# A change to a kernel

A Trainium2 kernel in raw Bass. Each change is traced through the code before it is run; then its result is given, and at the end why.

## The inputs

From the reference program:

~~~python
kernel_name = 'mk_adaln_ffn_d2_seqx_r4_a1afc7'
~~~

The reference program's inputs, by name, type and shape:

~~~text
x: float32 [32, 64, 1024]
cond_128: float32 [32, 128]
fside_S_0: float32 [64]
L0_cond_weight: float32 [64, 16, 9]
L0_cond_c_weight: float32 [64, 128]
L0_ffn_weight: float32 [1024, 1024]
L0_ffn_bias: float32 [1024]
L0_ffn_lora_A: float32 [3, 16, 1024]
L0_ffn_lora_B: float32 [3, 1024, 16]
L0_ffn_lora_start_indices: int32 [4]
L1_cond_W0: float32 [128, 128]
L1_cond_b0: float32 [128]
L1_cond_W1: float32 [128, 128]
L1_cond_b1: float32 [128]
L1_cond_W2: float32 [128, 8]
L1_cond_b2: float32 [8]
L1_cond_weight: float32 [8, 64, 64, 1]
L1_cond_bias_k: float32 [8, 64]
L1_ffn_A: float32 [64, 16, 1024]
L1_ffn_B: float32 [64, 1024, 16]
L1_ffn_Wr: float32 [64, 1024]
~~~

## The kernel

This version passes the check below. Parts that the changes do not touch are left out, as marked.

~~~python
from contextlib import ExitStack
import concourse.bass as bass
from concourse import mybir
# ... lines 4 to 9 stand in the diff
P = 128
NB, C, L = 32, 64, 1024
GROUPS = 4
GB = NB // GROUPS
NT = GB * C // P
TOK = NT * P
CG, CI, TAPS = 4, 16, 9
PH = 8
Q = L // PH
NCH = L // P
HALF = 512
KR_E, RANK, TOPK = 64, 16, 16
LORA = 3 * 16
FIRST = (("ident", 128), ("cond", 32), ("c_weight", 64), ("fside", 1), ("frow", 64), ("b0", 1), ("b1", 1), ("w2", 8), ("b2", 8))
LATER = (("mix_b", 64), ("batch_row", 32), ("adapter", 1), ("one", 1), ("mix_w", 512))
LORA_LO = 64
LORA_M = LORA_LO + LORA
# ... lines 27 to 45 left out
def adaln_ffn_kernel(nc, conv_x, x, taps, pieces, first_consts, hidden_w, later_consts, lora_a, lora_b,
                     starts, wr, expand, spread, out):
    with ExitStack() as ctx:
        def sb(name, shape, dt=F32):
            return ctx.enter_context(nc.sbuf_tensor(name, shape, dt))
        def sem(name):
            return ctx.enter_context(nc.semaphore(name))
# ... lines 53 to 55 left out
        x1 = sb("x1", [P, NT, L])
# ... lines 57 to 62 left out
        partial = sb("partial", [P, 2, HALF])
        toep = sb("toep", [P, CG, 2, P])
        ones = sb("ones", [P, P])
        cond_bc = sb("cond_bc", [P, GB, C])
        mixb_bc = sb("mixb_bc", [P, GB, C])
        agg = sb("agg", [P, NT, C])
# ... lines 69 to 76 stand in the diff
        lora_s2 = sb("lora_s2", [P, TOK], F32R)
        lora_mask = sb("lora_mask", [P, NB])
        top = sb("top", [P, NT, 16])
        left = sb("left", [P, 2, NT, KR_E])
        expd = sb("expd", [P, NT, KR_E])
        gate = sb("gate", [P, NT, KR_E])
        stat = sb("stat", [P, 3, NT])
# ... lines 84 to 88 left out
        hid = sb("hid", [P, 2, NB])
        ctx_t = sb("ctx_t", [P, GB])
        biases = sb("biases", [NB, 2, C])
        att = sb("att", [NB, 3, KC])
        attstat = sb("attstat", [NB, 3])
        att_t = sb("att_t", [P, NB])
        att_pair = sb("att_pair", [P, NB // 2, KC])
        def columns(tile, names, name):
            at = 0
            for n, w in names:
                if n == name:
                    return tile[:, at:at + w]
                at += w
        ident, cond_t, cw_t, fs, frow, b0s, b1s, w2s, b2s = (columns(consts1, FIRST, n) for n, _ in FIRST)
# ... lines 103 to 108 stand in the diff
        w1s = gate[:, 2:4, :].rearrange("p t e -> p (t e)")
        hidden_stage = gate[:, :, :].rearrange("p t e -> p (t e)")
        att_diag = expd[:, :, :].rearrange("p t e -> p (t e)").rearrange("p (b k) -> p b k", k=KC)
        reached = left[:, 0, 0:2, :].rearrange("p t e -> p (t e)").rearrange("p (n b) -> p n b", b=NB)
        count = left[:, 0, 2, :].rearrange("p (n b) -> p n b", b=NB)
        lora_b_stage = x1[:, 1, :]
        diag = x1[0:C, 2, 0:GB * C].rearrange("p (b c) -> p b c", b=GB)
        banks = [ctx.enter_context(nc.psum_tensor(f"bank{i}", [P, HALF], F32)) for i in range(8)]
# ... lines 117 to 119 left out
        s_later = sem("s_later")
        s_starts = sem("s_starts")
        s_lora_a = sem("s_lora_a")
        s_lora_b = sem("s_lora_b")
        s_wr = sem("s_wr")
        s_ones = sem("s_ones")
# ... lines 126 to 129 left out
        s_p_att = sem("s_p_att")
# ... lines 131 to 136 left out
        s_const_hi = sem("s_const_hi")
# ... lines 138 to 140 left out
        s_adapter = sem("s_adapter")
        s_const_lo = sem("s_const_lo")
# ... lines 143 to 165 left out
        s_conv = sem("s_conv")
        s_lora_h = sem("s_lora_h")
# ... lines 168 to 173 stand in the diff
        s_mix = sem("s_mix")
        s_item = sem("s_item")
# ... lines 176 to 186 left out
        s_gate_hi = sem("s_gate_hi")
        s_gates_out = sem("s_gates_out")
# ... lines 189 to 194 stand in the diff
        def step_used(eng, g, n):
            if n < 14:
# ... lines 197 to 240 left out
        def _(sp):
            def load_raw(r, piece):
                sp.dma_start(raw[:, r % RAWS, :], pieces[piece]).then_inc(s_raw[r % RAWS], 16)
# ... lines 244 to 246 left out
            def load_x(g, th, h):
                cols = slice(h * HALF, (h + 1) * HALF)
# ... lines 249 to 254 left out
            def store(g, t, h, read):
                sp.wait_ge(s_o, g * 22 + read)
                cols = slice(h * HALF, (h + 1) * HALF)
# ... lines 258 to 265 left out
            def cond_bias(g):
                sp.wait_ge(s_item, g * ITEMS + CONV0 + GB)
# ... lines 268 to 270 left out
            def mix_bias(g):
                sp.wait_ge(s_item, g * ITEMS + MIX0 + NCH)
# ... lines 273 to 275 left out
            def first_raw(n):
                sp.dma_start(raw_first(n), pieces[n]).then_inc(s_raw[n % 3], 16)
            def load_weights(unit, i):
                piece = (0, 0, 16, 16)[unit] + (0, 4, 2, 6)[i] + unit % 2
                sp.dma_start(raw_weights(unit, i), pieces[piece]).then_inc(s_comb_in[i], 16)
            def keep_weights(unit, step):
                i = (0, 1, 3, 2)[step]
                at = (0, 0, 8, 8)[unit] + 2 * step + unit % 2
                sp.wait_ge(s_comb_lo, 4 * unit + step + 1)
                sp.dma_start(kept[at, 0], kept_hi(unit, i).bitcast(F32)).then_inc(s_comb[i], 16)
                sp.dma_start(kept[at, 1], kept_lo(unit, i).bitcast(F32)).then_inc(s_comb[i], 16)
# ... lines 287 to 294 left out
            sp.dma_start(hidden_stage, hidden_w).then_inc(s_hidden_w, 16)
# ... lines 296 to 299 left out
            sp.dma_start(starts_i[:, :], starts.to_broadcast([P, 4])).then_inc(s_starts, 16)
            first_raw(1)
            sp.dma_start(consts2[:, :], later_consts).then_inc(s_later, 16)
            sp.dma_start(lora_a_raw, lora_a).then_inc(s_lora_a, 16)
            first_raw(2)
            sp.dma_start(lora_b_stage, lora_b).then_inc(s_lora_b, 16)
            sp.dma_start(wr_raw, wr).then_inc(s_wr, 16)
            def first_group():
# ... lines 308 to 314 left out
                next_raw(4)
                sp.wait_ge(s_lo, CONV0 + GB)
# ... lines 317 to 323 stand in the diff
                    for th in range(2):
                        load_x(0, th, h)
                next_raw(6)
                next_raw(7)
                sp.wait_ge(s_out_ctx, 16)
# ... lines 329 to 333 left out
                for i in range(4):
                    sp.wait_ge(s_comb_in[i], 16)
# ... lines 336 to 351 left out
                for i in range(4):
                    sp.wait_ge(s_comb_in[i], 32)
# ... lines 354 to 379 left out
            def group(g, last):
# ... lines 381 to 421 left out
                if g == 1:
                    for i in range(4):
                        sp.wait_ge(s_comb[i], 32 * 4)
# ... lines 425 to 458 left out
            for i in range(4):
                sp.wait_ge(s_stored[i], 32 * GROUPS)
        @block.gpsimd
# ... lines 462 to 471 stand in the diff
                    nonlocal step
                    ins.then_inc(s_adapter, 1)
                    step += 1
                    if wait:
                        pool.wait_ge(s_adapter, step)
                pool.wait_ge(s_later, 16)
                pool.wait_ge(s_starts, 16)
                then(pool.tensor_copy(starts_f[:, :], starts_i[:, :]))
                for n in range(4):
                    then(pool.tensor_scalar(reached[:, n, :], brow, starts_f[:, n:n + 1], None, ALU.is_ge), n == 3)
                low, high, least = count[:, 0, :], count[:, 1, :], lora_mask[:, :]
                then(pool.tensor_scalar(low, reached[:, 0, :], -1.0, 2.0, ALU.mult, ALU.add))
                then(pool.tensor_tensor(low, low, reached[:, 1, :], ALU.mult))
                then(pool.tensor_tensor(low, low, reached[:, 0, :], ALU.add))
                then(pool.tensor_tensor(high, reached[:, 3, :], low, ALU.subtract), False)
                then(pool.tensor_scalar(least, reached[:, 2, :], 3.0, None, ALU.mult))
# ... lines 488 to 494 stand in the diff
                for k in range(KC):
                    weight = att_pair[:, at, k:k + 1].to_broadcast([P, NT, C])
                    matrix = mixw[:, k:k + 1, :].to_broadcast([P, NT, C])
                    if k == 0:
                        pool.tensor_tensor(agg[:, :, :], weight, matrix, ALU.mult).then_inc(s_agg, 1)
                    else:
                        pool.tensor_tensor(agg_part[:, :, :], weight, matrix, ALU.mult).then_inc(s_agg, 1)
                        pool.wait_ge(s_agg, step + 2 * k)
                        pool.tensor_tensor(agg[:, :, :], agg[:, :, :], agg_part[:, :, :], ALU.add).then_inc(s_agg, 1)
                        pool.wait_ge(s_agg, step + 2 * k + 1)
            def onto_diagonal():
                for b in range(2):
# ... lines 507 to 523 stand in the diff
            load_taps(act, 0)
            load_taps(act, 2)
            act.dma_start(consts1[:, :], first_consts).then_inc(s_first, 16)
            def split_raw(g, n):
                r = RAW_AT[n]
                raw_landed(act, g, r)
                act.activation(piece_hi[:, n % SLOTS, :], raw[:, r % RAWS, :], ACT.Copy).then_inc(s_piece_hi, 1)
            def split_hi(g, item, to, of):
                act.wait_ge(s_item, g * ITEMS + item + 1)
                act.activation(to, of, ACT.Copy).then_inc(s_hi, 1)
            def conv_hi(g, b):
                split_hi(g, CONV0 + b, u_conv(u_hi, b), u_conv(work, b))
            def sums_hi(g, at):
                for i, done in ((S1, 1), (S2, 3), (S4, 4), (S3, 4)):
                    act.wait_ge(s_sum, g * 8 - 8 + at + done)
                    of = (quarter(1, 1), quarter(0, 0), quarter(1, 0), quarter(0, 1))[i]
                    act.activation(sum_part(v_hi, i), of, ACT.Copy).then_inc(s_sum_hi, 1)
            def first_product(g, stage, to):
# ... lines 542 to 545 left out
                for s in range(2):
                    won(act, g, stage, 0, s)
# ... lines 548 to 556 stand in the diff
            def gates_exp(g):
                act.wait_ge(s_topk, 7 * g + 3)
                for t in range(NT):
                    act.activation(expd[:, t, :], left[:, 1, t, :], ACT.Exp,
                                   bias=stat[:, 0, t:t + 1]).then_inc(s_exp, 1)
            def gates_out(g, bank):
                act.wait_ge(s_gate_t, g + 1)
                act.activation(gate_t, banks[bank][0:KR_E, :], ACT.Copy).then_inc(s_gate_hi, 1)
                act.wait_ge(s_gate_hi, g + 1)
                act.dma_start(gates, gate_t).then_inc(s_gates_out, 16)
            def spread_gates(c):
                rows = gates[c * 8:(c + 1) * 8, None, :].to_broadcast([8, RANK, TOK])
                act.dma_start(gate_x[:, c % GATES, :], rows).then_inc(s_gate_x[c % GATES], 16)
# ... lines 570 to 573 left out
            def combined_hi(unit, step):
                i = (0, 1, 3, 2)[step]
                act.wait_ge(s_comb_sum, 4 * unit + step + 1)
                act.activation(kept_hi(unit, i), raw_weights(unit, i), ACT.Copy).then_inc(s_comb_hi, 1)
            def first_group():
                def hidden(n):
# ... lines 580 to 582 left out
                    act.activation(hid[:, n, :], banks[0][:, 0:NB], ACT.Gelu, bias=(b0s, b1s)[n]).then_inc(s_hid, 1)
                def spread_first():
                    act.wait_ge(s_p_ctx_bc, 1)
                    act.activation(cond_bc[:, :, :].rearrange("p b c -> p (b c)"), banks[1][:, :],
                                   ACT.Copy).then_inc(s_ctx_bc, 1)
                def biases_out(n, ready, step, done):
                    act.wait_ge(ready, step)
                    act.dma_start(spread[n:n + 1, :].rearrange("a (b c) -> (a b) c", c=C), biases[:, n, :]).then_inc(done, 16)
                def mix_bias():
                    act.wait_ge(s_out_mixb, 16)
                    act.dma_start(mixb_bc[:, :, :].rearrange("p b c -> p (b c)"),
                                  spread[1:2, 0:GB * C].to_broadcast([P, GB * C])).then_inc(s_mixb_bc, 16)
                def logits_exp():
                    act.wait_ge(s_att, 1)
# ... lines 597 to 608 stand in the diff
                    if n >= SLOTS:
                        piece_used(act, n - SLOTS)
                    act.activation(piece_hi[:, n % SLOTS, :], raw_first(n), ACT.Copy).then_inc(s_piece_hi, 1)
                hidden(0)
                spread_first()
                for b in range(GB):
# ... lines 615 to 621 left out
                    if b == 4:
                        split_first(1)
# ... lines 624 to 630 stand in the diff
                split_first(4)
# ... lines 632 to 637 stand in the diff
                    combined_hi(0, step)
                split_first(7)
# ... lines 640 to 681 left out
            def group(g, last):
# ... lines 683 to 688 left out
                        act.wait_ge(s_conv, g * GB + 1)
                        split_raw(g, 3)
# ... lines 691 to 696 stand in the diff
                next_split(15)
                for i, c in enumerate(CHUNKS):
# ... lines 699 to 731 left out
            first_group()
            for g in range(1, GROUPS):
# ... lines 734 to 740 stand in the diff
                dve.tensor_tensor(piece_lo[:, n % SLOTS, :], raw[:, r % RAWS, :],
                                  piece_hi[:, n % SLOTS, :].bitcast(F32), ALU.subtract).then_inc(s_piece_lo, 1)
            def split_lo(g, item, to, of, hi):
                dve.wait_ge(s_hi, g * ITEMS + item + 1)
                dve.tensor_tensor(to, of, hi, ALU.subtract).then_inc(s_lo, 1)
            def conv_item(b, bank):
                bias = cond_bc[:, b:b + 1, :].rearrange("p a (g o) -> p (a g) o", g=CG)
                dve.tensor_tensor(u_conv(work, b),
                                  banks[bank][:, :].rearrange("p (g j o) -> p g j o", g=CG, j=PH),
                                  bias[:, :, None, :].to_broadcast([P, CG, PH, CI]), ALU.add).then_inc(s_item, 1)
            def conv_lo(g, b):
                split_lo(g, CONV0 + b, u_conv(u_lo, b), u_conv(work, b), u_conv(u_hi, b).bitcast(F32))
            def masked(g, bank):
                dve.wait_ge(s_lora_h, g + 1)
                mask = lora_mask[0:LORA_M, bass.ds(g * GB, GB)]
                dve.tensor_tensor(lora_h[0:LORA_M, :].rearrange("p (b c) -> p b c", b=GB),
# ... lines 757 to 766 stand in the diff
            def add_partial(bank, s, done):
                dve.tensor_tensor(partial[:, s, :], partial[:, s, :], banks[bank][:, :], ALU.add).then_inc(done, 1)
            def mix_item(g, i, c, bank):
                dve.wait_ge(s_mix, g * NCH + i + 1)
                dve.tensor_tensor(work[:, c, :], banks[bank][:, :], mixb_bc[:, :, :].rearrange("p b c -> p (b c)"),
                                  ALU.add).then_inc(s_item, 1)
            def mix_lo(g, i, c):
                split_lo(g, MIX0 + i, v_lo[:, c, :], work[:, c, :], v_hi[:, c, :].bitcast(F32))
            def choose(g, bank):
                dve.wait_ge(s_score_n, g + 1)
                scores = left[:, 1, :, :]
                dve.tensor_reduce(scores.rearrange("p t e -> p (t e)"),
                                  banks[bank][:, :].rearrange("p (t a e) -> p t e a", t=NT, a=2), AX_X,
                                  ALU.add).then_inc(s_topk, 1)
# ... lines 781 to 786 left out
                dve.tensor_scalar(stat[:, 0, :], top[:, :, 0:1].rearrange("p t a -> p (t a)"), -1.0, None,
                                  ALU.mult).then_inc(s_topk, 1)
# ... lines 789 to 805 left out
                for t in range(NT):
                    last = dve.scalar_tensor_tensor(out=expd[:, t, :], in0=left[:, 1, t, :], scalar=NEG,
                                                    in1=expd[:, t, :], op0=ALU.is_equal, op1=ALU.mult,
                                                    accum_out=stat[:, 1, t:t + 1])
                last.then_inc(s_topk, 1)
                dve.wait_ge(s_topk, 7 * g + 7)
                dve.reciprocal(stat[:, 2, :], stat[:, 1, :]).then_inc(s_recip, 1)
                dve.wait_ge(s_recip, g + 1)
                for t in range(NT):
                    dve.tensor_scalar(gate[:, t, :], expd[:, t, :], stat[:, 2, t:t + 1], 2.0, ALU.mult,
                                      ALU.mult).then_inc(s_gate, 1)
            def gated(g, c, bank):
                dve.wait_ge(s_h, g * NCH + c + 1)
                dve.wait_ge(s_gate_x[c % GATES], g * (16 * NCH // GATES) + 16 * (c // GATES + 1))
                dve.tensor_tensor(work[:, c, :], banks[bank][:, :], gate_x[:, c % GATES, :], ALU.mult).then_inc(s_item, 1)
            def gated_lo(g, c):
                split_lo(g, H0 + c, u_lo[:, c, :], work[:, c, :], u_hi[:, c, :].bitcast(F32))
            def combine(unit, part=None):
                b11, b12, b21, b22 = (raw_weights(unit, i) for i in range(4))
                if part != 1:
                    for i in range(4):
                        dve.wait_ge(s_comb_in[i], 16 * (unit + 1))
                    dve.tensor_tensor(b11, b12, b11, ALU.subtract).then_inc(s_comb_sum, 1)
                    dve.tensor_tensor(b12, b22, b12, ALU.subtract).then_inc(s_comb_sum, 1)
# ... lines 830 to 832 left out
                dve.tensor_tensor(b22, b22, b11, ALU.subtract).then_inc(s_comb_sum, 1)
                dve.wait_ge(s_comb_sum, 4 * unit + 3)
                dve.tensor_tensor(b21, b21, b22, ALU.subtract).then_inc(s_comb_sum, 1)
            def combined_lo(unit, step):
                i = (0, 1, 3, 2)[step]
                dve.wait_ge(s_comb_hi, 4 * unit + step + 1)
                dve.tensor_tensor(kept_lo(unit, i), raw_weights(unit, i), kept_hi(unit, i).bitcast(F32),
                                  ALU.subtract).then_inc(s_comb_lo, 1)
            def first_group():
                def context():
                    dve.wait_ge(s_first, 16)
                    dve.wait_ge(s_p_ctx, 1)
                    dve.tensor_scalar(ctx_t[0:C, :], banks[3][0:C, 0:GB], fs[0:C], None, ALU.add).then_inc(s_ctx, 1)
                    dve.wait_ge(s_ctx, 1)
                    dve.tensor_tensor(diag, ident[0:C, None, 0:C].to_broadcast([C, GB, C]),
                                      ctx_t[0:C, :, None].to_broadcast([C, GB, C]), ALU.mult).then_inc(s_ctx, 1)
# ... lines 849 to 854 stand in the diff
                def softmax():
                    dve.wait_ge(s_att_exp, 1)
                    dve.reciprocal(attstat[:, 2:3], attstat[:, 1:2]).then_inc(s_att, 1)
                    dve.wait_ge(s_att, 2)
                    dve.tensor_scalar(att[:, 1, :], att[:, 0, :], attstat[:, 2:3], None, ALU.mult).then_inc(s_att, 1)
                    dve.wait_ge(s_att, 3)
                    dve.tensor_tensor(att_diag[0:NB], ident[0:NB, 0:NB, None].to_broadcast([NB, NB, KC]),
                                      att[:, 1, None, :].to_broadcast([NB, NB, KC]), ALU.mult).then_inc(s_mixb, 1)
                def mix_weights():
                    dve.wait_ge(s_p_att, 1)
                    dve.tensor_copy(att_t[0:KC, :], banks[6][0:KC, 0:NB]).then_inc(s_mixb, 1)
                    dve.wait_ge(s_p_att, 2)
                    both = banks[5][:, 0:NB * KC].rearrange("p (t b k) -> p t b k", b=2, k=KC)
                    dve.tensor_copy(att_pair[0:C], both[0:C, :, 0, :])
                    dve.tensor_copy(att_pair[C:P], both[C:P, :, 1, :]).then_inc(s_att, 1)
                def mix_bias():
# ... lines 871 to 877 stand in the diff
                    dve.tensor_tensor(to, of, hi.bitcast(F32), ALU.subtract).then_inc(s_const_lo, 1)
                def split_first(n):
                    dve.wait_ge(s_piece_hi, n + 1)
                    dve.tensor_tensor(piece_lo[:, n % SLOTS, :], raw_first(n),
                                      piece_hi[:, n % SLOTS, :].bitcast(F32), ALU.subtract).then_inc(s_piece_lo, 1)
                for b in range(GB):
# ... lines 884 to 888 left out
                    conv_item(b, 4 + b % 4)
                    if b:
# ... lines 891 to 896 stand in the diff
                        softmax_max()
                    if b == 6:
# ... lines 899 to 904 left out
                mix_weights()
                const_lo(1)
# ... lines 907 to 913 stand in the diff
                lora_rest(0)
                combine(0, 1)
# ... lines 916 to 920 left out
                for h in range(2):
                    for t in range(NT):
                        dve.wait_ge(s_x[2 * (t // 2) + h], 16)
                        dve.wait_ge(s_ffn, h * NT + t + 1)
                        add(banks[4 * h + t][:, :], t, h, s_f)
# ... lines 926 to 984 left out
            def group(g, last):
# ... lines 986 to 993 left out
                def sum_lo(at, i):
                    done = (1, 2, 4, 3)[i]
                    dve.wait_ge(s_sum_hi, g * 8 - 8 + at + done)
                    of = (quarter(1, 1), quarter(0, 0), quarter(1, 0), quarter(0, 1))[i]
# ... lines 998 to 1160 left out
        def _(pe):
            pe.wait_ge(s_ones, 1)
            for _ in range(WARM_UP):
                pe.matmul(banks[7][:, 0:P], ones[:, :], ones[:, :], start=True, stop=True)
            def product(to, left_hi, left_lo, right_hi, right_lo, first, last):
                pe.matmul(to, left_hi, right_hi, start=first, stop=False)
                pe.matmul(to, left_hi, right_lo, start=False, stop=False)
                return pe.matmul(to, left_lo, right_hi, start=False, stop=last)
            def split_done(g, item):
                pe.wait_ge(s_lo, g * ITEMS + item + 1)
            def columns_piece(n, c):
                return (piece_hi[:, n % SLOTS, c * HALF:(c + 1) * HALF], piece_lo[:, n % SLOTS, c * HALF:(c + 1) * HALF])
            def conv(b, bank, cg):
                for h in range(2):
                    mm = pe.matmul(banks[bank][:, cg * P:(cg + 1) * P], conv_in[:, b, cg, h:h + Q],
                                   toep[:, cg, 1 - h, :], start=(h == 0), stop=(h == 1))
                return mm
            def lora_first(g, bank):
                for k in range(NCH):
                    for part in (u_hi, u_lo):
# ... lines 1181 to 1191 stand in the diff
                    mm = pe.matmul(banks[bank][:, t * P:(t + 1) * P], x1[:, t, c * P:(c + 1) * P],
                                   blockdiag[:, t, :], start=True, stop=True)
                mm.then_inc(s_mix, 1)
            def score(g, i, c, bank):
                split_done(g, MIX0 + i)
                pe.matmul(banks[bank][:, :], wr_r[:, c, :], v_hi[:, c, :], start=(i == 0), stop=False)
                mm = pe.matmul(banks[bank][:, :], wr_r[:, c, :], v_lo[:, c, :], start=False, stop=(i == NCH - 1))
                if i == NCH - 1:
                    mm.then_inc(s_score, 1)
            def h_part(c, n, bank, ks, order):
                for k in ks:
                    cols = slice(k * P, (k + 1) * P)
                    mm = product(banks[bank][:, :], piece_hi[:, n % SLOTS, cols], piece_lo[:, n % SLOTS, cols],
# ... lines 1205 to 1218 left out
            def first_group():
                def context():
                    pe.wait_ge(s_first, 16)
                    pe.matmul(banks[3][0:C, 0:GB], cw_t, cond_t[:, 0:GB], start=True, stop=True).then_inc(s_p_ctx, 1)
# ... lines 1223 to 1239 left out
                def mix_weights():
                    pe.wait_ge(s_mixb, 1)
                    pe.wait_ge(s_item, CONV0 + 7)
                    pe.transpose(banks[6][0:KC, 0:NB], att[:, 1, :], ident[0:NB, 0:NB]).then_inc(s_p_att, 1)
                    pe.matmul(banks[5][:, 0:NB * KC], ones[0:NB, :], att_diag[0:NB].rearrange("p b k -> p (b k)"),
                              start=True, stop=True).then_inc(s_p_att, 1)
                def mix_bias():
                    pe.wait_ge(s_mixb, 2)
                    pe.wait_ge(s_later, 16)
                    pe.wait_ge(s_item, CONV0 + 5)
                    pe.matmul(banks[4][0:NB, 0:C], att_t[0:KC, :], mixb[0:KC, :], start=True, stop=True).then_inc(s_p_att, 1)
                def piece_ready(n):
                    pe.wait_ge(s_piece_lo, n + 1)
                def ffn_piece(n):
                    h, j = n // 4, n % 4
                    piece_ready(n)
# ... lines 1256 to 1261 stand in the diff
                                         u_lo[:, k, t * P:(t + 1) * P], *columns_piece(n, c), k == 0, False)
# ... lines 1263 to 1276 stand in the diff
                        piece_ready(8 + c)
                        if c == 7:
# ... lines 1279 to 1312 left out
                pe.wait_ge(s_const_lo, 1)
                lora_first(0, 4)
                ffn_piece(3)
                pe.wait_ge(s_lora_masked, 1)
                for n in range(4, 8):
                    ffn_piece(n)
                for i in range(NCH + LAG):
                    if i < NCH:
                        if i == 0:
                            pe.wait_ge(s_bd, 2)
# ... lines 1323 to 1357 left out
            def group(g):
# ... lines 1359 to 1399 left out
                split_done(g, CONV0 + 7)
                pe.wait_ge(s_o, g * 22)
# ... lines 1402 to 1429 stand in the diff
                    if c >= 6 and ks[0] == 0:
                        pe.wait_ge(s_item, g * ITEMS + H0 + c - 5)
                    h_part(c, 14 + c, H_BANKS[c], ks, CHUNKS if c == 0 else range(NCH))
                for i in range(NCH + LAG):
                    if i < NCH:
                        if i == 0:
                            pe.wait_ge(s_bd, 2 * g + 2)
# ... lines 1437 to 1476 left out
def kernel(x, cond_128, fside_S_0, L0_cond_weight, L0_cond_c_weight, L0_ffn_weight, L0_ffn_bias,
# ... lines 1478 to 1492 left out
    rows = np.arange(P)
    adapter = (rows % LORA_LO) // RANK
    def side_by_side(names, parts):
        for (name, width), part in zip(names, parts, strict=True):
# ... lines 1497 to 1533 left out
~~~

## The check

Each version is built for the chip and then run in the instruction-level simulator with its race detector on. The run must end, and the outputs must be finite and agree with the reference within bounds. A version can fail by a data race, a semaphore race, a deadlock, NaN or inf, wrong values, a read of memory that it has not written, or a refusal by the build. The simulator fills memory that was never written with NaN and refuses most reads of bytes that still belong to an earlier tile.

## Change 1, to the kernel above

~~~diff
--- before.py
+++ after.py
@@ -4,6 +4,7 @@
 F32 = mybir.dt.float32
 F32R = mybir.dt.float32r
 I32 = mybir.dt.int32
+U32 = mybir.dt.uint32
 ALU = mybir.AluOpType
 ACT = mybir.ActivationFunctionType
 AX_X = mybir.AxisListType.X
@@ -69,8 +70,8 @@
         agg_part = sb("agg_part", [P, NT, C])
         blockdiag = sb("blockdiag", [P, NT, P])
         lora_a_r = sb("lora_a_r", [P, PH, LORA_M], F32R)
-        lora_m1 = sb("lora_m1", [P, L], F32R)
-        lora_m2 = sb("lora_m2", [P, L], F32R)
+        lora_m = sb("lora_m", [P, 4, HALF], F32R)
+        lora_row = sb("lora_row", [P, NB // 2], U32)
         wr_r = sb("wr_r", [P, NCH, P], F32R)
         small = sb("small", [P, TOK])
         lora_s1 = sb("lora_s1", [P, TOK], F32R)
@@ -103,6 +104,9 @@
         mixb, brow, acol, ecol, mixw = (columns(consts2, LATER, n) for n, _ in LATER)
         mixw = mixw.rearrange("p (k c) -> p k c", c=C)
         lora_h, score_t, gate_t = small, small, small[0:KR_E, :]
+        place = ones[:, :]
+        place_r = place.bitcast(F32R)
+        lora_m1, lora_m2 = (lora_m[:, 2 * n:2 * n + 2, :].rearrange("p s n -> p (s n)") for n in range(2))
         lora_a_raw = small[:, 0:PH * LORA].rearrange("p (k m) -> p k m", m=LORA)
         wr_raw = blockdiag[:, :, :].rearrange("p t n -> p (t n)").rearrange("p (k m) -> p k m", m=KR_E)
         w0s = gate[:, 0:2, :].rearrange("p t e -> p (t e)")
@@ -168,6 +172,13 @@
         s_lora_masked = sem("s_lora_masked")
         s_lora_s = sem("s_lora_s")
         s_lora_lo = sem("s_lora_lo")
+        s_lora_rest = sem("s_lora_rest")
+        s_lora_placed = sem("s_lora_placed")
+        s_lora_rows = sem("s_lora_rows")
+        s_gather = [sem(f"s_gather{slot}") for slot in range(4)]
+        s_row = sem("s_row")
+        s_rows = sem("s_rows")
+        s_place = sem("s_place")
         s_ffn = sem("s_ffn")
         s_fin = sem("s_fin")
         s_bd = sem("s_bd")
@@ -189,6 +200,7 @@
         s_gate_x = [sem(f"s_gate_x{n}") for n in range(GATES)]
         s_h = sem("s_h")
         gates = nc.dram_tensor("gates", (KR_E, TOK), F32, kind="Internal").ap()
+        lora_rows = nc.dram_tensor("lora_rows", (2, 160, HALF), F32, kind="Internal").ap()
         kept = nc.dram_tensor("kept", (16, 2, P, L), F32, kind="Internal").ap()
         def raw_landed(eng, g, r):
             eng.wait_ge(s_raw[r % RAWS], g * (16 * 10) + 16 * (r // RAWS - 1))
@@ -317,7 +329,7 @@
                 for i in range(4):
                     load_weights(0, i)
                 next_raw(5)
-                sp.wait_ge(s_const_hi, 4)
+                sp.wait_ge(s_const_hi, 3)
                 sp.wait_ge(s_const_lo, 3)
                 sp.wait_ge(s_p_ctx_bc, 1)
                 for h in range(2):
@@ -462,10 +474,7 @@
         def _(pool):
             pool.memset(ones[:, :], 1.0).then_inc(s_ones, 1)
             pool.memset(lora_a_r[:, :, :].bitcast(F32), 0.0).then_inc(s_ones, 1)
-            pool.memset(lora_s2[:, :].bitcast(F32), 0.0).then_inc(s_ones, 1)
-            pool.wait_ge(s_ones, 3)
-            pool.memset(lora_s2[96:P, :].bitcast(F32), 1.0).then_inc(s_ones, 1)
-            pool.wait_ge(s_ones, 4)
+            pool.memset(lora_s1[:, :].bitcast(F32), 0.0).then_inc(s_ones, 1)
             def adapters():
                 step = 0
                 def then(ins, wait=True):
@@ -488,7 +497,64 @@
                 then(pool.tensor_tensor(high, high, reached[:, 2, :], ALU.mult))
                 then(pool.tensor_tensor(high, high, least, ALU.add))
                 then(pool.tensor_tensor(high, high, low, ALU.add))
-                then(pool.tensor_scalar(lora_mask[:, :], high, 2.0, acol, ALU.subtract, ALU.is_equal))
+                then(pool.tensor_scalar(lora_mask[:, :], high, 2.0, acol, ALU.subtract, ALU.is_equal), False)
+                least_row, quarter_row, row = (stat[:, 1, n:n + 1] for n in range(3))
+                then(pool.tensor_scalar(low, high, 2.0, 0.0, ALU.subtract, ALU.max), False)
+                then(pool.tensor_scalar(least_row, acol, 3.0, 2.0, ALU.is_ge, ALU.mult), False)
+                then(pool.tensor_scalar(quarter_row, acol, 2.0, 32.0, ALU.is_ge, ALU.mult))
+                pool.wait_ge(s_row, 1)
+                then(pool.tensor_tensor(row, quarter_row, stat[:, 0, 0:1], ALU.add), False)
+                then(pool.tensor_scalar(low, low, least_row, 48.0, ALU.max, ALU.mult))
+                then(pool.tensor_scalar(low, low, row, None, ALU.add))
+                for b in range(2):
+                    rows = slice(b * C, (b + 1) * C)
+                    then(pool.tensor_copy(lora_row[rows, :], low[rows, :].rearrange("p (t b) -> p t b", b=2)[:, :, b]))
+            def placement():
+                first, second = agg_part[:, 0, 0:RANK], agg_part[:, 0, RANK:2 * RANK]
+                halves = place_r[:, :].rearrange("p (b j) -> p b j", b=2)
+                pool.wait_ge(s_p_att, 2)
+                pool.memset(place[:, :], 0.0).then_inc(s_place, 1)
+                pool.tensor_tensor(first, ident[:, 0:RANK], ident[:, RANK:2 * RANK], ALU.add).then_inc(s_place, 1)
+                pool.tensor_tensor(second, ident[:, LORA_LO:LORA_LO + RANK],
+                                   ident[:, LORA_LO + RANK:LORA_LO + 2 * RANK], ALU.add).then_inc(s_place, 1)
+                pool.wait_ge(s_place, 3)
+                for n in range(2):
+                    pool.tensor_tensor(halves[:, :, n * RANK:(n + 1) * RANK],
+                                       first[:, None, :].to_broadcast([P, 2, RANK]),
+                                       ident[:, None, 2 * RANK:3 * RANK].to_broadcast([P, 2, RANK]),
+                                       ALU.add).then_inc(s_place, 1)
+                pool.tensor_tensor(halves[:, :, 2 * RANK:3 * RANK], second[:, None, :].to_broadcast([P, 2, RANK]),
+                                   ident[:, None, LORA_LO + 2 * RANK:LORA_M].to_broadcast([P, 2, RANK]),
+                                   ALU.add).then_inc(s_place, 1)
+                pool.tensor_copy(halves[:, :, LORA:LORA + 2],
+                                 ident[:, None, LORA:LORA + 1].to_broadcast([P, 2, 2])).then_inc(s_place, 1)
+                pool.wait_ge(s_place, 7)
+            def store_rows():
+                pool.wait_ge(s_const_hi, 2)
+                pool.wait_ge(s_const_lo, 2)
+                for h in range(2):
+                    cols = slice(h * HALF, (h + 1) * HALF)
+                    by_adapter = lora_rows[h, 0:3 * LORA, :].rearrange("(a j) n -> a j n", a=3)
+                    for part, rows in ((0, lora_m1[0:LORA, cols]), (1, lora_m2[LORA_LO:LORA_M, cols]),
+                                       (2, lora_m1[0:LORA, cols])):
+                        pool.dma_start(by_adapter[:, part * RANK:(part + 1) * RANK, :],
+                                       rows.bitcast(F32)).then_inc(s_rows, 16)
+                    pool.dma_start(lora_rows[h, 3 * LORA:3 * LORA + 1, :],
+                                   lora_m1[LORA:LORA + 1, cols].bitcast(F32)).then_inc(s_rows, 16)
+                    pool.dma_start(lora_rows[h, 3 * LORA + 1:3 * LORA + 2, :],
+                                   lora_m2[LORA_M:LORA_M + 1, cols].bitcast(F32)).then_inc(s_rows, 16)
+                    pool.dma_start(lora_rows[h, 3 * LORA + 2:3 * LORA + RANK, :],
+                                   lora_m1[LORA + 1:LORA + RANK - 1, cols].bitcast(F32)).then_inc(s_rows, 16)
+                pool.wait_ge(s_rows, 16 * 12)
+            def gather(g, h, t, slot):
+                at = g * NT + t
+                pool.indirect_dma_start(lora_m[:, slot, :].bitcast(F32), None,
+                                        lora_rows.rearrange("h r n -> (h r) n"),
+                                        bass.IndirectOffsetOnAxis(ap=lora_row[:, at:at + 1], axis=0),
+                                        element_offset=h * 160 * HALF).then_inc(s_gather[slot], 16)
+            def gathered(count):
+                for slot in range(4):
+                    pool.wait_ge(s_gather[slot], 16 * count)
             def mix_weights(g):
                 at = slice(g * NT, (g + 1) * NT)
                 step = g * (2 * KC - 1)
@@ -507,17 +573,36 @@
                     rows = slice(b * C, (b + 1) * C)
                     pool.tensor_copy(blockdiag[rows, :, rows], agg[rows, :, :]).then_inc(s_bd, 1)
             adapters()
+            store_rows()
+            for t in range(NT):
+                gather(0, 0, t, (t + 2) % 4)
+            gathered(1)
+            placement()
             pool.wait_ge(s_att, 4)
             mix_weights(0)
             pool.wait_ge(s_const_lo, 3)
             pool.memset(blockdiag[:, :, :], 0.0).then_inc(s_ones, 1)
-            pool.wait_ge(s_ones, 5)
+            pool.wait_ge(s_ones, 4)
             for g in range(GROUPS):
                 pool.wait_ge(s_conv, g * GB + 1)
                 onto_diagonal()
+                pool.wait_ge(s_bd, 2 * g + 2)
+                if g == 0:
+                    pool.wait_ge(s_ffn, 4)
+                    for t in range(NT):
+                        gather(0, 1, t, t)
+                    pool.wait_ge(s_ffn, 8)
+                else:
+                    for pair in range(2):
+                        pool.wait_ge(s_ffn, g * 8 + 2 * pair + 2)
+                        for s in range(2):
+                            gather(g, 1 - pair, 2 + s, 2 * pair + s)
                 if g < GROUPS - 1:
-                    pool.wait_ge(s_ffn, g * 8 + 1)
-                    pool.wait_ge(s_bd, 2 * g + 2)
+                    for pair in range(2):
+                        pool.wait_ge(s_ffn, g * 8 + 2 * pair + 6)
+                        for s in range(2):
+                            gather(g + 1, 1 - pair, s, 2 * pair + s)
+                    gathered(2 * g + 3)
                     mix_weights(g + 1)
         @block.scalar
         def _(act):
@@ -548,9 +633,15 @@
                     act.activation(partial[:, s, :], banks[to[s]][:, :], ACT.Copy).then_inc(s_partial, 1)
             def lora_parts(g):
                 act.wait_ge(s_lora_masked, g + 1)
-                act.activation(lora_s1[0:LORA_M, :], lora_h[0:LORA_M, :], ACT.Identity,
-                               bias=ecol[0:LORA_M, 0:1]).then_inc(s_lora_s, 1)
-                act.activation(lora_s2[LORA_LO:LORA_M, :], lora_h[0:LORA, :], ACT.Copy).then_inc(s_lora_s, 1)
+                act.activation(lora_s2[0:LORA_LO, :], lora_h[0:LORA_LO, :], ACT.Identity,
+                               bias=ecol[0:LORA_LO, 0:1]).then_inc(s_lora_s, 1)
+            def lora_placed(g, bank):
+                act.wait_ge(s_lora_placed, g + 1)
+                for b in range(2):
+                    rows = slice(b * C, (b + 1) * C)
+                    of = banks[bank][rows, :].rearrange("p (t b c) -> p t b c", b=2, c=C)[:, :, b, :]
+                    act.activation(lora_s1[rows, :].rearrange("p (t b c) -> p t b c", b=2, c=C)[:, :, b, :], of,
+                                   ACT.Copy).then_inc(s_lora_rows, 1)
             def score_out(g, bank):
                 act.wait_ge(s_score, g + 1)
                 act.activation(score_t[:, :], banks[bank][:, :], ACT.Copy).then_inc(s_score_t, 1)
@@ -597,12 +688,11 @@
                     act.activation(att[:, 0, :], banks[2][0:NB, 0:KC], ACT.Exp, bias=attstat[:, 0:1],
                                    accum_out=attstat[:, 1:2]).then_inc(s_att_exp, 1)
                 def const_hi(n):
-                    if n != 2:
-                        act.wait_ge((s_lora_a, s_lora_b, None, s_wr)[n], 16)
+                    act.wait_ge((s_lora_a, s_lora_b, s_wr)[n], 16)
                     if n == 0:
-                        act.wait_ge(s_ones, 4)
-                    to, of = ((lora_a_r[:, :, 0:LORA], lora_a_raw), (lora_m1[:, :], lora_b_stage),
-                              (lora_m2[0:LORA_LO, :], x1[0:LORA_LO, 1, :]), (wr_r[:, :, 0:KR_E], wr_raw))[n]
+                        act.wait_ge(s_ones, 3)
+                    to, of = ((lora_a_r[:, :, 0:LORA], lora_a_raw), (lora_m1, lora_b_stage),
+                              (wr_r[:, :, 0:KR_E], wr_raw))[n]
                     act.activation(to, of, ACT.Copy).then_inc(s_const_hi, 1)
                 def split_first(n):
                     act.wait_ge(s_raw[n % 3], 16 * (n // 3 + 1))
@@ -624,7 +714,7 @@
                     if b == 5:
                         const_hi(0)
                         logits_exp()
-                for n in range(1, 4):
+                for n in range(1, 3):
                     const_hi(n)
                 split_first(2)
                 split_first(3)
@@ -632,6 +722,7 @@
                 biases_out(1, s_mixb, 3, s_out_mixb)
                 mix_bias()
                 lora_parts(0)
+                lora_placed(0, 5)
                 split_first(5)
                 split_first(6)
                 for step in range(4):
@@ -691,6 +782,7 @@
                 first_product(g, 0, (4, 5))
                 sums_hi(g, 0)
                 lora_parts(g)
+                lora_placed(g, 0)
                 next_split(8)
                 next_split(9)
                 next_split(14)
@@ -734,7 +826,7 @@
                 group(g, g == GROUPS - 1)
         @block.vector
         def _(dve):
-            dve.wait_ge(s_ones, 4)
+            dve.wait_ge(s_ones, 3)
             def split_raw(g, n):
                 r = RAW_AT[n]
                 dve.wait_ge(s_piece_hi, g * RAWS_G + (5 + r))
@@ -757,10 +849,14 @@
                                   banks[bank][0:LORA_M, :].rearrange("p (b c) -> p b c", b=GB),
                                   mask[:, :, None].to_broadcast([LORA_M, GB, C]), ALU.mult).then_inc(s_lora_masked, 1)
             def lora_rest(g):
-                dve.wait_ge(s_lora_s, 2 * g + 1)
+                dve.wait_ge(s_lora_s, g + 1)
                 dve.wait_ge(s_lora_masked, g + 1)
-                dve.tensor_tensor(lora_s2[0:LORA, :], lora_h[0:LORA, :], lora_s1[0:LORA, :].bitcast(F32),
-                                  ALU.subtract).then_inc(s_lora_lo, 1)
+                rest = left[LORA_LO:LORA_M].rearrange("p a t e -> p (a t e)")
+                dve.tensor_tensor(rest, lora_h[0:LORA, :], lora_s2[0:LORA, :].bitcast(F32),
+                                  ALU.subtract).then_inc(s_lora_rest, 1)
+                dve.wait_ge(s_lora_rest, g + 1)
+                dve.tensor_tensor(lora_s2[LORA_LO:LORA_M, :], lora_h[LORA_LO:LORA_M, :], rest,
+                                  ALU.add).then_inc(s_lora_lo, 1)
             def add(of, t, h, done):
                 half = x1[:, t, h * HALF:(h + 1) * HALF]
                 dve.tensor_tensor(half, half, of, ALU.add).then_inc(done, 1)
@@ -849,6 +945,12 @@
                 def rest_of_context():
                     dve.wait_ge(s_p_ctx, 2)
                     dve.tensor_copy(biases[:, 0, :], banks[2][0:NB, 0:C]).then_inc(s_ctx, 1)
+                def row_numbers():
+                    dve.wait_ge(s_later, 16)
+                    dve.scalar_tensor_tensor(out=left[:, 1, 0:2, :].rearrange("p t e -> p (t e)").rearrange(
+                        "p (n b) -> p n b", b=NB), in0=ident.rearrange("p (n b) -> p n b", b=NB), scalar=1.0,
+                        in1=brow[:, None, :].to_broadcast([P, P // NB, NB]), op0=ALU.mult, op1=ALU.mult,
+                        accum_out=stat[:, 0, 0:1]).then_inc(s_row, 1)
                 def softmax_max():
                     dve.wait_ge(s_p_logit, 1)
                     dve.tensor_reduce(attstat[:, 0:1], banks[2][0:NB, 0:KC], AX_X, ALU.max, negate=True).then_inc(s_att, 1)
@@ -871,7 +973,7 @@
                     dve.wait_ge(s_p_att, 3)
                     dve.tensor_copy(biases[:, 1, :], banks[4][0:NB, 0:C]).then_inc(s_mixb, 1)
                 def const_lo(n):
-                    dve.wait_ge(s_const_hi, (1, 2, 4)[n])
+                    dve.wait_ge(s_const_hi, n + 1)
                     to, of, hi = ((lora_a_r[:, :, LORA_LO:LORA_M], lora_a_raw, lora_a_r[:, :, 0:LORA]),
                                   (lora_m2[LORA_LO:P, :], x1[LORA_LO:P, 1, :], lora_m1[LORA_LO:P, :]),
                                   (wr_r[:, :, KR_E:P], wr_raw, wr_r[:, :, 0:KR_E]))[n]
@@ -891,6 +993,7 @@
                         conv_lo(0, b - 1)
                     if b == 1:
                         rest_of_context()
+                        row_numbers()
                     if b == 4:
                         split_first(0)
                     if b == 5:
@@ -907,7 +1010,7 @@
                 const_lo(2)
                 split_first(3)
                 mix_bias()
-                dve.wait_ge(s_adapter, 14)
+                dve.wait_ge(s_adapter, 22)
                 split_first(4)
                 combine(0, 0)
                 masked(0, 4)
@@ -1181,11 +1284,13 @@
                         mm = pe.matmul(banks[bank][0:LORA_M, :], lora_a_r[:, k, :], part[:, k, :],
                                        start=(k == 0 and part is u_hi), stop=(k == NCH - 1 and part is u_lo))
                 mm.then_inc(s_lora_h, 1)
-            def lora_second(h, t, bank, start):
-                pe.matmul(banks[bank][:, :], lora_s1[0:LORA_M, t * P:(t + 1) * P],
-                          lora_m1[0:LORA_M, h * HALF:(h + 1) * HALF], start=start, stop=False)
-                pe.matmul(banks[bank][:, :], lora_s2[0:LORA_M + 1, t * P:(t + 1) * P],
-                          lora_m2[0:LORA_M + 1, h * HALF:(h + 1) * HALF], start=False,
+            def lora_place(g, bank):
+                pe.wait_ge(s_lora_lo, g + 1)
+                pe.matmul(banks[bank][:, :], place_r[0:LORA_M, :], lora_s2[0:LORA_M, :], start=True,
+                          stop=True).then_inc(s_lora_placed, 1)
+            def lora_second(gathered, t, slot, bank, start):
+                pe.wait_ge(s_gather[slot], gathered)
+                pe.matmul(banks[bank][:, :], lora_s1[:, t * P:(t + 1) * P], lora_m[:, slot, :], start=start,
                           stop=True).then_inc(s_ffn, 1)
             def mix(c, bank):
                 for t in range(NT):
@@ -1256,6 +1361,9 @@
                     for t in range(NT):
                         if n == 0:
                             split_done(0, CONV0 + 2 * t + 1)
+                        if n == 3 and t == NT - 1:
+                            pe.wait_ge(s_place, 7)
+                            lora_place(0, 5)
                         for c in range(2):
                             k = 2 * j + c
                             mm = product(banks[4 * h + t][:, :], u_hi[:, k, t * P:(t + 1) * P],
@@ -1263,14 +1371,11 @@
                         if t == NT - 1:
                             mm.then_inc(s_piece_used, 1)
                         if n == 7:
-                            lora_second(1, t, 4 + t, False)
+                            lora_second(32, t, t, 4 + t, False)
                     if n == 3:
-                        pe.wait_ge(s_lora_s, 2)
-                        pe.wait_ge(s_lora_lo, 1)
-                        pe.wait_ge(s_const_hi, 3)
-                        pe.wait_ge(s_const_lo, 2)
+                        pe.wait_ge(s_lora_rows, 2)
                         for t in range(NT):
-                            lora_second(0, t, t, False)
+                            lora_second(16, t, (t + 2) % 4, t, False)
                 order = tuple(range(NCH))
                 def h_of(c, ks):
                     if ks[0] == 0:
@@ -1402,28 +1507,27 @@
                 lora_first(g, 0)
                 sum_ready(1)
                 winograd(4, (2, 3), v_hi, v_lo, sum_of(S1), True)
+                lora_place(g, 0)
                 sum_ready(2)
                 pe.wait_ge(s_partial, g * 4 - 2)
                 winograd(6, (4, 5), v_hi, v_lo, sum_of(S2), True)
                 sum_ready(3)
-                pe.wait_ge(s_lora_masked, g + 1)
+                pe.wait_ge(s_lora_rows, 2 * g + 2)
                 winograd(8, (1, 0), v_hi, v_lo, sum_of(S4), False)
-                pe.wait_ge(s_lora_s, 2 * g + 2)
-                pe.wait_ge(s_lora_lo, g + 1)
-                for s in range(2):
-                    lora_second(1, s, 1 - s, False)
+                for s in range(2):
+                    lora_second(g * 32 + 16, s, s, 1 - s, False)
                 sum_ready(4)
                 pe.wait_ge(s_f, g * 24 + 6)
                 winograd(10, (2, 3), v_hi, v_lo, sum_of(S3), True)
                 for s in range(2):
-                    lora_second(0, s, 6 + s, False)
+                    lora_second(g * 32 + 16, s, 2 + s, 6 + s, False)
                 pe.wait_ge(s_f, g * 24 + 8)
                 for s in range(2):
-                    lora_second(1, 2 + s, 4 + s, True)
+                    lora_second(g * 32 + 32, 2 + s, s, 4 + s, True)
                 pe.wait_ge(s_f, g * 24 + 12)
                 winograd(12, (1, 0), u_hi, u_lo, block_of(1, 1), False)
                 for s in range(2):
-                    lora_second(0, 2 + s, 1 - s, False)
+                    lora_second(g * 32 + 32, 2 + s, 2 + s, 1 - s, False)
                 def h_of(c, ks):
                     if ks[0] == 0 and c:
                         raw_ready(14 + c)
~~~

### Trace

1. Hunks in order.
- `U32` added.
- `lora_m1`/`lora_m2` become views of `lora_m` [P, 4, HALF] (slots 0-1 and 2-3); new `lora_row` U32 [P, 16].
- `place` aliases `ones`; `place_r` is its F32R view.
- New semaphores `s_lora_rest`, `s_lora_placed`, `s_lora_rows`, `s_gather[0..3]`, `s_row`, `s_rows`, `s_place`.
- DRAM `lora_rows` (2, 160, HALF).
- SP: `s_const_hi` wait 4 to 3.
- Pool: the `lora_s2` memsets and their `s_ones` 3 and 4 waits go; a `lora_s1` memset comes.
- Pool `adapters`: row numbers through `stat`, `low`, `lora_row`; new `placement`, `store_rows`, `gather`, `gathered`.
- Pool main sequence: new calls and `s_ffn` waits; `s_ones` 5 to 4.
- ACT `lora_parts` writes `lora_s2[0:64]`; `lora_placed` writes `lora_s1` from a bank.
- ACT `const_hi`: three calls; `lora_placed(0, 5)`, `lora_placed(g, 0)`.
- DVE: `s_ones` 3; `lora_rest` through `left[64:112]`; `row_numbers`; `const_lo` waits n + 1; `s_adapter` 22.
- PE: `lora_place` (banks 5, 0); `lora_second` is one matmul from a gathered slot, with new waits.

2. `s_adapter` count. Old increments: 1 copy + 4 `is_ge` + 3 `low` + `high` + `least` + 3 `high` + `lora_mask` = 14, the old constant. New: `low` 15, `least_row` 16, `quarter_row` 17, `row` 18, `low` 19, `low` 20, copies 21 and 22. The DVE wait for 22 matches.

3. `s_const_hi`: calls n = 0, 1, 2 give 3; SP waits 3; `const_lo(n)` waits n + 1 for its own `hi`. `s_ones`: three memsets, then `blockdiag` makes 4. These counts close.

4. Operand legality in `lora_rest`. First instruction: inputs `lora_h[0:LORA, :]` and `lora_s2[0:LORA, :]` both start at partition 0, output at 64. `left` flattens to 2·4·64 = 512 = TOK columns. Second: `lora_h[LORA_LO:LORA_M]` and `rest` both start at 64. The Trainium skill, "VectorE: DVE Perf Modes", says the compiler refuses `tensor_tensor` whose SBUF inputs start on different partitions; here they agree.

5. Pool copies `tensor_copy(lora_row[rows, :], low[rows, :]...)` start at 0 and 64, SBUF on both sides, and cover all 128 × 16 entries before the first `gather`; `then` waits for 22.

6. Row range. `stat[:, 0, 0:1]` is the sum of `ident`·`brow` = p mod 32 if `brow` counts 0..31 (host lines left out). `acol` = (p mod 64)//16. `row` = p mod 32 + 32 for the upper half = p mod 64. `low` = max(max(high − 2, 0), `least_row`)·48 + `row`. For adapter 2 and p mod 64 = 47: 96 + 47 = 143. For p mod 64 in 48..63, `least_row` = 2: rows 144..159. All below 160 while the adapter is at most 2.

7. Are all 160 rows written? Three parts cover 0..143, then row 144, row 145, rows 146..159 from `lora_m1[49:63]` (14 rows). Six DMAs per half, 12 × 16 = 192, the full count waited. Sources: `lora_m1` is written whole by `const_hi(1)` (wait `s_const_hi` 2), `lora_m2[64:128]` by `const_lo(1)` (wait `s_const_lo` 2). The destination `[3, 16, 512]` meets a source `[48, 512]`, and the destination is F32 behind a bitcast of F32R; what the builder demands of these shapes the Trainium skill does not say.

8. First gathers overwrite `lora_m` slots 2, 3, 0, 1 after `s_rows` 192, so the stores have read them, and `const_lo(1)`, the other reader, finished before `s_const_lo` 2. Ordered.

9. `s_gather` counts. Each slot: 16 after the first four; 32 after `gather(0, 1, t, t)`; 48 after the prefetch for g = 1, and `gathered(3)` waits 48. Group 1 PE waits g·32 + 16 = 48 for slot s with (h = 1, t = s) and slot 2 + s with (h = 0, t = s), matching `gather(g + 1, 1 - pair, s, 2 * pair + s)`. Then 64 for (t = 2 + s). g = 3: 112 and 128. Slot reuse: `s_ffn` 4 covers the four reads of group 0 half 0; `g*8 + 2` frees slots 0, 1, `+4` slots 2, 3, `+6` and `+8` likewise. Each gather on a slot follows a matmul that waited for the previous one, so one DMA is in flight per semaphore.

10. `placement` overwrites `ones` after `s_p_att` 2, which is the `mix_weights` matmul reading `ones[0:NB, :]`; matmuls finish in order, so the warm-up reads are past. Scratch `agg_part[:, 0, 0:32]` is reused by `mix_weights` only after `s_place` 7. Closed.

11. `stat`. DVE `row_numbers` writes `stat[:, 0, 0:1]`, Pool reads it after `s_row` 1; DVE reuses `stat` in `choose`, after the wait for 22. `row_numbers` writes `left[:, 1, 0:2]`, Pool's `reached`/`count` lie in `left[:, 0]`: disjoint. `rest` spans `left[64:112]` including `low`; Pool's last read is increment 22, and `lora_rest(0)` follows that wait.

12. Bank 5 in group 0. `lora_place(0, 5)` is issued in `ffn_piece(3)` at t = 3; half 0 accumulates in banks 0-3, so no group is cleared. DVE's `mix_weights` reads of bank 5 precede `lora_rest(0)`, which waits on later instructions, and PE waits `s_lora_lo` 1. ACT's read ends before `s_lora_rows` 2, waited before `ffn_piece(4)` writes bank 5. Bank 4 keeps `s_lora_masked` 1.

13. Deadlock in group 0? PE at `lora_place` needs `lora_rest(0)`. DVE before it runs `split_first(4)`, which needs ACT `split_first(4)`, which waits `piece_used(4 - SLOTS)` when 4 ≥ SLOTS. Piece 3's `s_piece_used` now follows `lora_place`; a cycle needs SLOTS = 1, and the old PE code already waited `s_lora_lo` before piece 4. Pool's chain (`store_rows` needs `s_const_lo` 2, `placement` needs `s_p_att` 2) depends on no later PE work.

14. Bank 0 in group g. `lora_first(g, 0)`, DVE `masked`, then `lora_place` after `s_lora_lo` g + 1, which follows `s_lora_masked`; ACT reads; `winograd(8, (1, 0))` waits `s_lora_rows` 2g + 2. That `winograd` has last argument False; the old code also had foreign data in bank 0 before it, and its start flag is in lines left out. A cycle would need DVE's `lora_rest(g)` or ACT's `lora_parts(g)` to sit behind PE stage 6: ACT's `sums_hi(g, 0)` waits only on `s_sum`; DVE's order is left out.

15. Overwrite of `lora_s1` by `lora_placed(g)`: waits `s_lora_placed`, a matmul later than all of group g − 1's readers. Off-diagonal blocks stay zero from the memset. `lora_s2[0:112]` is fully written: ACT rows 0..63, DVE rows 64..111. The old rows 96..127 of ones are replaced by `ecol` on row 48, placed on columns 48 and 49.

16. Same-engine neighbours on Pool: `lora_mask` now has no wait, but increments 15 and 16 touch other bytes; `row` (18) is unwaited beside `low` (19), independent, and 20 follows the wait for 19. The removed `s_ffn` g·8 + 1 wait before `mix_weights` is replaced by larger ones.

17. No printed line yields a certain fault. The riskiest accesses are the gathers into `lora_m` slots, closed by the `s_ffn` waits and `pe.wait_ge(s_gather[slot], gathered)`. Residual risk lies in the build: F32R operands (`lora_m`, `place_r`) filled through F32 views by DMA and memset, and the unequal DMA shapes. The forecast is a pass, with a build refusal next.

Verdict before the run: it passes the check (chance of passing: 50 in 100).

### Result

The version passed the check. It also gave the right result on a Trainium2 chip.

## Why change 1 passed

A near version failed with a data race:

~~~text
RaceCondition: Serialization hazard (Pool instruction with Q7 core 0 reading SBUF partitions 64-79 then Pool instruction with Q7 core 4 reading SBUF partitions 64-79): the earlier instruction is Pool instruction #71 and engine Pool is only synchronized with Pool instructions through #69 when the current instruction issues; two Q7 cores both reading, or both writing, the same 16 SBUF partitions at the same time can corrupt data and hang the Pool engine (seen on trn2 hardware). Make the Pool engine wait for the earlier instruction's completion before it issues the current one.
Earlier instruction:
[cut]
~~~

From that version to this one:

~~~diff
--- before.py
+++ after.py
@@ -587,4 +587,5 @@
                 pool.wait_ge(s_conv, g * GB + 1)
                 onto_diagonal()
+                pool.wait_ge(s_bd, 2 * g + 2)
                 if g == 0:
                     pool.wait_ge(s_ffn, 4)
@@ -603,5 +604,4 @@
                             gather(g + 1, 1 - pair, s, 2 * pair + s)
                     gathered(2 * g + 3)
-                    pool.wait_ge(s_bd, 2 * g + 2)
                     mix_weights(g + 1)
         @block.scalar
~~~

The most fragile place is the new Pool neighbour pair: the copies of `onto_diagonal()` followed by `gather`. `pool.wait_ge(s_bd, 2 * g + 2)` directly after `onto_diagonal()` makes both copies complete before any later gather issues.

In the near version that wait stood only before `mix_weights(g + 1)`. For g = 0 the next wait, `s_ffn` 4, is raised in `ffn_piece(3)`, before `pe.wait_ge(s_bd, 2)`, so it orders nothing about the copies. The message's ids fit this: synchronized through #69, likely the `blockdiag` memset, and earlier instruction #71, likely the second copy, which reads `agg[rows, :, :]` from partition 64. The later one is likely the first gather, reading `lora_row`. In the original kernel no gather followed the copies, and the `s_bd` wait came before the next Pool instruction.

The rule comes from the message: two Q7 cores must not read the same 16 partitions at once. The Trainium skill, "GPSIMD Engine Reference", says consecutive Pool instructions are no barrier between cores. The near version on a chip: not run.

The trace in hindsight. Steps 8 and 9 closed the `lora_m` slot reuse with correct counts, and step 17 rested on them. The trace never examined `onto_diagonal()` followed by `gather`, nor the moved `s_bd` wait that protects it; step 16 skipped that pair.

Step 16 is false in "increments 15 and 16 touch other bytes": 15 reads `high` and 16 reads `acol`, both also read by increment 14. Step 7 is false in "the destination is F32 behind a bitcast of F32R": in `store_rows` the bitcast is on the source, `rows.bitcast(F32)`, and the destination `lora_rows` is declared F32.

Steps 6, 14 and 15 rested on left-out lines (`brow`, the `winograd` start flag, `ecol`). The pass settles the doubts of steps 7 and 17: the build accepted the F32 views of F32R tiles and the unequal DMA shapes.

To carry over. When a change puts a new Pool instruction, an indirect DMA included, directly after a Pool instruction on a partition slice such as 64 to 127, check for a wait on the earlier one's completion semaphore between them, even if they share no bytes.
